# A change to a kernel

A Trainium2 kernel in raw Bass. Each change is traced through the code before it is run; then its result is given, and at the end why.

## The inputs

From the reference program:

~~~python
kernel_name = 'mk_perceiver_d1_seqx_r4_0feb3e'
~~~

The reference program's inputs, by name, type and shape:

~~~text
x: float32 [16, 64, 256]
ctx_1024: float32 [16, 1601, 256]
mask_Bx1x1xS2_bk0: bool [16, 1, 1, 1601]
L0_xattn_Wq: float32 [256, 256]
L0_xattn_Wk: float32 [256, 256]
L0_xattn_Wv: float32 [256, 256]
L0_xattn_Wo: float32 [256, 256]
L0_xattn_rel_bias: float32 [16, 32]
L0_attn_W_attn: float32 [768, 256]
L0_attn_W_proj: float32 [256, 256]
L0_ffn_q_w: float32 [1024, 256]
L0_ffn_k_w: float32 [1024, 256]
L0_ffn_v_w: float32 [64, 256, 128]
L0_ffn_o_w: float32 [64, 128, 256]
L0_ffn_sel_v_w: float32 [64, 256]
L0_ffn_sel_o_w: float32 [64, 256]
L0_ffn_route_scale: float32 [1]
~~~

## The kernel

This version passes the check below. Parts that the changes do not touch are left out, as marked.

~~~python
import math
from contextlib import ExitStack
import numpy as np
import concourse.bass as bass
from concourse import mybir
F32 = mybir.dt.float32
F32R = mybir.dt.float32r
BF16 = mybir.dt.bfloat16
U8 = mybir.dt.uint8
ALU = mybir.AluOpType
ACT = mybir.ActivationFunctionType
AX = mybir.AxisListType
P = 128
B, TQ, DM = 16, 64, 256
TOK = B * TQ
NT = TOK // P
KT = DM // P
H, DK = 16, 16
HT = P // DK
# ... lines 20 to 23 left out
NC = len(CHUNKS)
# ... lines 25 to 27 left out
EPS = 1e-5
# ... lines 29 to 38 left out
def constants():
# ... lines 40 to 49 left out
    alibi = slopes[None, :, None] * dist[:, None, :]
    alibi = np.where((dist <= 0)[:, None, :], alibi, np.float32(-1e30)).reshape(TQ, H * TQ)
# ... lines 52 to 60 left out
def tok_rows(par):
    return slice(TQ * par, TQ * par + TQ)
def layer_norm_steps(v, x, stats, mv, rstd, xn, step, nc_scalar=None):
    for n in range(NT):
        v.bn_stats(stats[:, n, :], x[:, n, :]).then_inc(step, 1)
    v.wait_ge(step, NT)
    for n in range(NT):
        v.bn_aggr(mv[:, n, :], stats[:, n, :]).then_inc(step, 1)
    v.wait_ge(step, 2 * NT)
    v.tensor_scalar(rstd[:, :], mv[:, :, 1], EPS, None, ALU.add).then_inc(step, 1)
def prologue(nc, d, s, sb, sem):
    xn, xnT = s["xn"], s["xnT"]
    psW, psS, psO = s["psW"], s["psS"], s["psO"]
# ... lines 74 to 77 left out
    xn_ready = sem("pro_xn")
    turned = sem("pro_turned")
    xnT_out = sem("pro_xnT")
    q_full = sem("pro_q")
    q_out = sem("pro_q_out")
# ... lines 83 to 99 left out
    stats = sb("stats", [P, NT, 6], F32)
    mv = sb("mv", [P, NT, 2], F32)
    rstd = sb("rstd", [P, NT], F32)
# ... lines 103 to 117 left out
    wo_view = d["xWoT"].rearrange("(g j e) n -> j e g n", j=4, e=DK)
    NL = 16 * (len(dma_list) + 4)
    with nc.Block() as block:
        @block.sync
        def _(sp):
            for dst, src in dma_list:
                sp.dma_start(dst, src).then_inc(loads, 16)
            sp.wait_ge(consts, 1)
            for j in range(4):
                sp.dma_start(s["woP"][32 * j:32 * j + DK, :, :], wo_view[j]).then_inc(loads, 16)
            sp.wait_ge(loads, NL)
        @block.gpsimd
        def _(pool):
            pool.memset(s["woP"][:, :, :], 0.0).then_inc(consts, 1)
            pool.memset(s["ctx"][:, 1, :, CSPAN[-1][1]:CSPAN[-1][1] + 1], 0.0).then_inc(consts, 1)
            for par in range(2):
                pool.memset(s["V"][par][:, :, :, DK:DK + 1], 1.0).then_inc(consts, 1)
            pool.wait_ge(loads, NL)
            pool.tensor_copy(s["identb"][:, :], s["ident"][:, :]).then_inc(consts, 1)
            pool.wait_ge(w_hi, 1)
            pool.tensor_tensor(s["wL"][:, :, :, :], wkv[:, :, :, :], s["wH"][:, :, :, :].bitcast(F32), ALU.subtract)\
                .then_inc(consts, 1)
        @block.vector
        def _(v):
# ... lines 142 to 144 left out
            layer_norm_steps(v, s["x1"], stats, mv, rstd, xn, ln)
# ... lines 146 to 157 left out
                v.tensor_scalar(xn[:, n, :], s["x1"][:, n, :], mv[:, n, 0:1], rstd[:, n:n + 1],
                                ALU.subtract, ALU.mult).then_inc(xn_ready, 1)
# ... lines 160 to 178 left out
        def _(act):
            act.wait_ge(loads, NL)
            act.activation(s["wH"][:, :, :, :], wkv[:, :, :, :], ACT.Copy).then_inc(w_hi, 1)
            act.wait_ge(ln, 2 * NT + 1)
            act.activation(rstd[:, :], rstd[:, :], ACT.Sqrt).then_inc(root, 1)
        @block.tensor
        def _(pe):
# ... lines 186 to 214 left out
            for i in range(4):
                pe.wait_ge(q_out, 8)
# ... lines 217 to 224 left out
def cross_attention(nc, d, s, sb, sem):
    psS, psW, psO = s["psS"], s["psW"], s["psO"]
    ctx = s["ctx"]
    V = s["V"]
# ... lines 229 to 239 left out
    mx = [sb(f"mx{i}", [P, H // 2, NC + 1], F32) for i in range(2)]
# ... lines 241 to 244 left out
    PTR = 3
    pT = sb("pT", [P, PTR, H * TQ], F32)
    oT = sb("oT", [P, DM], F32)
    oR = sb("oR", [P, DM], F32)
    oN = oR
    x1 = s["x1"]
# ... lines 251 to 265 left out
    s_full = sem("s_full")
    s_read = sem("s_read")
    added = sem("added")
    pv_done = sem("pv_done")
    o_out = sem("o_out")
    d_full = sem("d_full")
# ... lines 272 to 277 stand in the diff
    SLOTS = [((0, 1, 2), (3, 4, 5), (6, 7, 8), (9, 10, 11))] + 3 * [((0, 1, 2, 3), (4, 5, 6, 7), (8, 9, 10, 11))]
    def exps(b, t):
        return SB * b + t + 2
    def adds(b, t):
        return 15 * b + (2 * t + 2 if t < 2 else t + 3)
    def at_least(eng, sm, value):
        if not (isinstance(value, int) and value <= 0):
            eng.wait_ge(sm, value)
    def wait_apart(eng, sm, value):
        eng.wait_ge(sm, value)
        eng.sem_inc(waited, 1)
# ... lines 289 to 297 left out
        bank = psW[:, u % 3, :]
# ... lines 299 to 328 left out
    def pe_shift(pe, b, par):
# ... lines 330 to 335 left out
        mm.then_inc(s_full, 1)
    def buf(t):
        return 0 if t == 0 else (t + 1) % 2
    def pe_scores(pe, b, par, t):
# ... lines 340 to 347 left out
        for g in range(HG):
            o = psS[0:kw, buf(t), g * 256:g * 256 + 256]
            for i, q in enumerate((qh, ql)):
                mm = pe.matmul(o, kHL[par][:, g, a:a + kw], q[par][:, g, :], start=(i == 0), stop=(i == 1),
                               skip_group_check=True)
        mm.then_inc(s_full, 1)
    def pe_values(pe, b, par, t):
# ... lines 355 to 358 left out
        for h in range(H):
            r, g = 32 * (h % 4), h // 4
            mm = pe.matmul(psO[r:r + DK + 1, g * TQ:g * TQ + TQ], V[par][0:kw, t, h, :],
                           pT[0:kw, t % PTR, h * TQ:h * TQ + TQ], start=(t == 0 and g == 0), stop=(t == NKT - 1),
                           skip_group_check=True)
        mm.then_inc(pv_done, 1)
    def pe_denominators(pe, b):
        pe.wait_ge(o_out, b + 1)
        pe.matmul(psO[:, 256:512], s["den_rows"][:, :], oT[:, :], start=True, stop=True,
                  skip_group_check=True).then_inc(d_full, 1)
# ... lines 369 to 424 left out
    def act_step(act, j, par, prep, main, fin, ahead):
# ... lines 426 to 428 left out
        for c in range(NC):
            for i, t in enumerate(CHUNKS[c]):
                if main and t == 0:
                    act.wait_ge(s_full, SB * b + 2)
                    act.activation(shift[:, :], psS[:, 1, :], ACT.Copy).then_inc(s_read, 1)
# ... lines 434 to 445 left out
    def dve_use(v, j, par, c, u):
        n = j * NC + c
        k0, w = CSPAN[c]
        if u < 2:
            w = width(c)
            for g in range(2):
                rows, other = slice(64 * g, 64 * g + 64), slice(64 - 64 * g, 128 - 64 * g)
                v.wait_ge(k_hi, 4 * n + 2 * u + g + 1)
                v.tensor_tensor(kHL[par][other, 2 * u + g, k0:k0 + w], psW[rows, u, 0:w],
                                kHL[par][rows, 2 * u + g, k0:k0 + w].bitcast(F32), ALU.subtract).then_inc(k_lo, 1)
        elif u >= 4:
# ... lines 457 to 459 left out
            if c == 0:
                v.tensor_tensor_reduce(bank[:, 0:NEAR], bank[:, 0:NEAR], near[:, p, :], 1.0, -3e38,
                                       ALU.add, ALU.max, mx[par][:, p, 0:1])
                v.tensor_tensor_reduce(bank[:, NEAR:w], bank[:, NEAR:w], mneg[par][:, NEAR:w], 1.0, -3e38,
                                       ALU.add, ALU.max, mx[par][:, p, 1:2]).then_inc(maxed, 1)
            else:
                v.tensor_tensor_reduce(bank[:, 0:w], bank[:, 0:w], mneg[par][:, k0:k0 + w], 1.0, -3e38,
                                       ALU.add, ALU.max, mx[par][:, p, c + 1:c + 2]).then_inc(maxed, 1)
    def dve_add(v, b, t):
# ... lines 469 to 471 left out
        v.wait_ge(s_full, SB * b + (1 if t == 0 else t + 2))
        o = psS[0:kw, buf(t), :]
        v.tensor_tensor(o, o, shift[0:kw, :], ALU.add).then_inc(added, 1)
        if t < 2:
            v.wait_ge(added, 15 * b + 2 * t + 1)
            v.tensor_tensor(o, o, s["dT"][0:kw, t, :], ALU.add).then_inc(added, 1)
    def dve_step(v, j, par, prep, main, fin, ahead, tile):
        f, b = j - 2, j - 1
        if fin:
            v.wait_ge(pv_done, NKT * (f + 1))
            v.tensor_copy(oT[:, :], psO[:, 0:DM]).then_inc(o_out, 1)
        for c in range(NC):
            for i, t in enumerate(CHUNKS[c]):
                if t == 1 and fin:
                    v.wait_ge(d_full, f + 1)
                    v.reciprocal(oR[:, :], psO[:, 256:512]).then_inc(o_step, 1)
                    v.wait_ge(o_step, 2 * f + 1)
                    v.tensor_tensor(oN[:, :], oT[:, :], oR[:, :], ALU.mult).then_inc(o_step, 1)
# ... lines 490 to 495 stand in the diff
                    if t == 0:
                        v.wait_ge(near_ready, j + 1)
                    for u in SLOTS[c][i]:
                        dve_use(v, j, par, c, u)
        if prep:
            k = 5 * j
            v.wait_ge(maxed, 32 * (j + 1))
            v.tensor_reduce(cm[:, :], mx[par][:, :, :], AX.X, ALU.max).then_inc(c_step, 1)
            v.wait_ge(c_step, k + 1)
            v.tensor_scalar(cm[:, :], cm[:, :], -1.0, None, ALU.mult).then_inc(c_step, 1)
# ... lines 506 to 508 left out
            v.tensor_tensor(cr[:, :], cm[:, :], cv[par][:, :, 0], ALU.subtract).then_inc(c_step, 1)
# ... lines 510 to 518 left out
    def pool_step(pool, j, par, ahead, half):
# ... lines 520 to 524 left out
        pool.tensor_scalar(mneg[par][:, :], m8[par][:, :], -1.0, NEG, ALU.add, ALU.mult).then_inc(mneg_ready, 1)
        pool.wait_ge(mneg_ready, j + 1)
        pool.tensor_tensor(near[:, :, :], s["dN"][:, :, :],
                           mneg[par][:, 0:NEAR].unsqueeze(1).to_broadcast([P, H // 2, NEAR]), ALU.add).then_inc(near_ready, 1)
        if late:
            pool.wait_ge(s_full, SB * (j - 1))
# ... lines 531 to 538 left out
        pool.tensor_tensor(ql[par][:, :, :], qb[:, :, :], qh[par][:, :, :].bitcast(F32), ALU.subtract).then_inc(q_ready, 1)
        if late:
            wait_apart(pool, s_read, SB * (j - 1))
        pool.tensor_copy(mc[par][:, :, :, :], s["mcols"][:, :, :, bass.ds(j, 1)]).then_inc(mc_ready, 1)
# ... lines 543 to 546 left out
    def sp_step(sp, j, par):
        late = not (isinstance(j, int) and j < 2)
        if late:
            sp.wait_ge(mneg_ready, j - 1)
        for c in range(NC):
# ... lines 552 to 555 left out
            if c == 0:
                sp.dma_start(m8[par][:, :], d["mask"][bass.ds(j, 1), :].to_broadcast([P, TK])).then_inc(mask_in[par], 16)
    def run(eng, step):
        step(eng, 0, 0, 0)
        step(eng, 1, 1, 0)
        with eng.Fori(0, B // 2 - 2) as i:
            step(eng, 2 * i + 2, 0, i + 1)
            step(eng, 2 * i + 3, 1, i + 1)
        for j in range(B - 2, B + 2):
            step(eng, j, j % 2, j // 2)
# ... lines 566 to 569 left out
    with nc.Block() as block:
        @block.sync
        def _(sp):
            run(sp, lambda e, j, par, half: parts(j)[0] and sp_step(e, j, par))
        @block.gpsimd
        def _(pool):
            run(pool, lambda e, j, par, half: parts(j)[0] and pool_step(e, j, par, parts(j)[3], half))
        @block.scalar
        def _(act):
            run(act, lambda e, j, par, half: act_step(e, j, par, *parts(j)))
        @block.vector
        def _(v):
            run(v, lambda e, j, par, half: dve_step(e, j, par, *parts(j), half - 1))
# ... lines 583 to 749 stand in the diff
    sp.dma_start(s["oraw"][par][:, :], d["ow"][bass.ds(h, 1), :, :].rearrange("a p f -> (a p) f")).then_inc(s["o_in"][par], 16)
def switch_head(nc, d, s, sb, ps, sem):
    x, ident = s["x2"], s["ident"]
    psV = ps("f_psV", [P, 4, 512])
    psU = ps("f_psU", [P, 2, 512])
    psC = ps("f_psC", [P, 2, 512])
    bankU = [psU[:, 0, :], psU[:, 1, :], psC[:, 0, :]]
# ... lines 757 to 763 stand in the diff
    NG = 2 * NT * 2
    gate = sb("f_gate", [P, FH, NT, 2, FE], F32)
    qkw, sel = s["qkw"], s["sel"]
    SCALE = 1.0 / math.sqrt(FP)
    vH, vL = [[sb(f"f_v{n}0", [P, KT, FE * FP], F32R)] for n in "HL"]
    oH, oL = [[sb(f"f_o{n}0", [P, FE * DM], F32R)] for n in "HL"]
    whi_v, whi_o = sem("f_whi_v"), sem("f_whi_o")
    wlo_v, wlo_o = sem("f_wlo_v"), sem("f_wlo_o")
    def piece(kind, par, q):
        if kind == "v":
            k, c = q // 2, slice(512 * (q % 2), 512 * (q % 2) + 512)
            return vH[par][:, k, c], vL[par][:, k, c], s["vraw"][par][:, k, c]
        c = slice(512 * q, 512 * q + 512)
        return oH[par][:, c], oL[par][:, c], s["oraw"][par][:, c]
    def act_cut(act, h, par, kind, q):
        if q == 0:
            act.wait_ge(s[f"{kind}_in"][par], 16 * (h // 2 + 1) if isinstance(h, int) else 8 * (h - par) + 16)
            if not (isinstance(h, int) and h < 2):
                act.wait_ge({"v": v_full, "o": u_full}[kind], {"v": 16, "o": 32}[kind] * (h - 1))
        hi, lo, raw = piece(kind, par, q)
        act.activation(hi, raw, ACT.Copy).then_inc({"v": whi_v, "o": whi_o}[kind], 1)
    def pool_cut(pool, h, par, kind, q):
        pool.wait_ge({"v": whi_v, "o": whi_o}[kind], 4 * h + q + 1)
        hi, lo, raw = piece(kind, par, q)
        pool.tensor_tensor(lo, raw, hi.bitcast(F32), ALU.subtract).then_inc({"v": wlo_v, "o": wlo_o}[kind], 1)
    xn_ready = sem("f_xn")
    x_turned = sem("f_x_turned")
    xs_ready = sem("f_xs_ready")
# ... lines 792 to 795 left out
    zeroed = sem("f_zeroed")
    qkw_hi = sem("f_qkw_hi")
    qkw_lo = sem("f_qkw_lo")
    qk_full = sem("f_qk_full")
    qk_out = sem("f_qk_out")
    s_full = sem("f_s_full")
    e_step = sem("f_e_step")
    p_ready = sem("f_p")
    den_read = sem("f_den_read")
    g_step = sem("f_g_step")
    t_full = sem("f_t_full")
    t_out = sem("f_t_out")
    GS = 22
    with ExitStack() as first:
        def sbf(name, shape, dt=F32):
            return first.enter_context(nc.sbuf_tensor(name, shape, dt))
        xn = sbf("f_xn_rows", [P, NT, DM])
        xs = sbf("f_xs", [P, KT, TOK])
# ... lines 814 to 816 left out
        E = sbf("f_E", [P, NT, TQ])
        pf = [sbf(f"f_pf{i}", [P, NT, P]) for i in range(2)]
        mx = sbf("f_mx", [P, NT])
# ... lines 820 to 825 left out
        def flat(a):
            return a.rearrange("p g e -> p (g e)")
        with nc.Block() as block:
            @block.gpsimd
            def _(pool):
                for i in range(2):
                    pool.memset(pf[i][:, :, :], 0.0).then_inc(zeroed, 1)
                def weights(h, par):
                    pool.wait_ge(qkw_hi, h + 1)
                    pool.tensor_tensor(wL[par][:, :, :], qkw[:, :, bass.ds(h, 1), :].rearrange("p k a f -> p (k a) f"),
                                       wH[par][:, :, :].bitcast(F32), ALU.subtract).then_inc(qkw_lo, 1)
                for i in range(4):
                    k, c = i // 2, slice(512 * (i % 2), 512 * (i % 2) + 512)
                    pool.wait_ge(xh_ready, i + 1)
                    pool.tensor_tensor(xL[:, k, c], xs[:, k, c], xH[:, k, c].bitcast(F32), ALU.subtract).then_inc(xl_ready, 1)
                weights(0, 0)
                weights(1, 1)
                for kind in "vo":
                    for q in range(4):
                        pool_cut(pool, 0, 0, kind, q)
                with pool.Fori(0, FH // 2 - 1) as i:
                    weights(2 * i + 2, 0)
                    weights(2 * i + 3, 1)
            @block.vector
            def _(v):
# ... lines 851 to 865 left out
                def gates(i, part):
                    count = [0 if part == 0 else 9]
                    def step(op):
                        count[0] += 1
                        op.then_inc(g_step, 1)
                        v.wait_ge(g_step, GS * i + count[0])
# ... lines 872 to 910 left out
            def _(act):
# ... lines 912 to 966 left out
            def _(pe):
# ... lines 968 to 983 left out
                def queries_keys(h, par):
                    pe.wait_ge(qkw_lo, h + 1)
                    for i in range(4):
# ... lines 987 to 992 left out
                        mm.then_inc(qk_full, 1)
                def turn(h, par):
                    pe.wait_ge(p_ready, 2 * h + 2)
                    for i in range(2):
                        if not (isinstance(h, int) and h == 0):
                            pe.wait_ge(t_out, 2 * (h - 1) + i + 1)
                        for n in range(4):
                            mm = pe.transpose(psU[:, i, n * P:n * P + P], pf[par][:, 4 * i + n, :], ident[:, :])
                        mm.then_inc(t_full, 1)
                def scores(h, par):
# ... lines 1003 to 1005 left out
                    else:
                        pe.wait_ge(e_step, 2 * (h - 1))
# ... lines 1008 to 1012 left out
                    mm.then_inc(s_full, 1)
# ... lines 1014 to 1032 left out
    part = sb("f_part", [P, 2, 2, DM], F32)
    acc = sb("f_acc", [P, NT, 2, DM], F32)
    v_full = sem("f_v_full")
    v_step = sem("f_v_step")
    c_full = sem("f_c_full")
    c_hi = sem("f_c_hi")
    c_lo = sem("f_c_lo")
    u_full = sem("f_u_full")
    u_step = sem("f_u_step")
    part_ready = sem("f_part_ready")
    acc_step = sem("f_acc_step")
    summed = sem("f_summed")
# ... lines 1045 to 1052 stand in the diff
        with eng.Fori(0, FH // 2 - 2) as i:
            head(2 * i + 2, 0, True)
            head(2 * i + 3, 1, True)
        head(FH - 2, 0, True)
        head(FH - 1, 1, False)
    def follower(h, par, t):
        return (h, par, t + 1) if t + 1 < NT else (h + 1, 1 - par, 0)
    def gate_of(h, t, w, e):
        return gate[:, bass.ds(h, 1), t, w, e:e + 1].rearrange("p a e -> p (a e)")
    with nc.Block() as block:
        @block.sync
        def _(sp):
            def reload(h, par):
                sp.wait_ge(wlo_v, 4 * (h - 1))
                sp.wait_ge(wlo_o, 4 * (h - 1))
                load_experts(sp, d, s, h, par)
            with sp.Fori(0, FH // 2 - 1) as i:
                reload(2 * i + 2, 0)
                reload(2 * i + 3, 1)
        @block.gpsimd
        def _(pool):
            pool.memset(acc[:, :, :, :], 0.0).then_inc(acc_step, 1)
            def add(i, t, x):
                pool.wait_ge(part_ready, 4 * i + 2 * x + 2)
                pool.wait_ge(acc_step, 2 * i + x + 1)
                pool.tensor_tensor(acc[:, t, :, :], acc[:, t, :, :], part[:, x, :, :], ALU.add).then_inc(acc_step, 1)
            def head(h, par, more):
                for t in range(NT):
                    i, r = NT * h + t, t % 2
                    pool.wait_ge(c_hi, 2 * i + 2)
                    if known(i, 2):
                        pool.wait_ge(u_full, 4 * (i - 1))
                    pool.tensor_tensor(cL[:, r, :], cf[:, r, :], cH[:, r, :].bitcast(F32), ALU.subtract).then_inc(c_lo, 1)
                    if known(i, 1):
                        add(i - 1, (t - 1) % NT, 1)
                    if more:
                        for kind, q in PIECES[t]:
                            pool_cut(pool, h + 1, 1 - par, kind, q)
                    add(i, t, 0)
            heads(pool, head)
            add(NT * FH - 1, NT - 1, 1)
        @block.scalar
        def _(act):
            def head(h, par, more):
                for t in range(NT):
                    i, r = NT * h + t, t % 2
                    act.wait_ge(c_full, i + 1)
                    if known(i, 2):
                        act.wait_ge(u_full, 4 * (i - 1))
                    act.activation(cH[:, r, :], bankC, ACT.Copy).then_inc(c_hi, 1)
                    if known(i, 2):
                        act.wait_ge(c_lo, i - 1)
                    act.activation(cf[:, r, :], bankC, ACT.Copy).then_inc(c_hi, 1)
                    if more:
                        for kind, q in PIECES[t]:
                            act_cut(act, h + 1, 1 - par, kind, q)
                    for x in range(2):
                        k = 2 * x + 1
                        act.wait_ge(u_full, 4 * i + k + 1)
                        if known(i, 1):
                            act.wait_ge(acc_step, 2 * (i - 1) + x + 2)
                        for e in range(2):
                            act.activation(part[:, x, e, :], bankU[k % 3][:, e * DM:e * DM + DM], ACT.Copy,
                                           scale=gate_of(h, t, 1, 2 * k + e)).then_inc(part_ready, 1)
            heads(act, head)
        @block.vector
        def _(v):
# ... lines 1120 to 1183 left out
        def _(pe):
            def values(h, par, t, x):
# ... lines 1186 to 1194 left out
                mm.then_inc(v_full, 1)
# ... lines 1196 to 1233 left out
def build(nc, d, out, stages=3):
    with ExitStack() as whole:
        def sem(name):
            return whole.enter_context(nc.semaphore(name))
        def keep(name, shape, dt):
            return whole.enter_context(nc.sbuf_tensor(name, shape, dt))
# ... lines 1240 to 1245 stand in the diff
            s["psS"] = st.enter_context(nc.psum_tensor("psS", [P, 2, 1024], F32))
            s["psW"] = st.enter_context(nc.psum_tensor("psW", [P, 3, 512], F32))
            s["psO"] = st.enter_context(nc.psum_tensor("psO", [P, 512], F32))
            s["identb"] = sb("identb", [P, P], BF16)
            s["head_rows"] = sb("head_rows", [P, 4], F32)
            s["den_rows"] = sb("den_rows", [P, P], F32)
            s["wH"] = sb("wH", [P, 2, KT, DM], F32R)
            s["wL"] = sb("wL", [P, 2, KT, DM], F32R)
            s["woP"] = sb("woP", [P, 4, DM], F32)
            s["qD"] = sb("qD", [P, 4, TOK], F32)
            s["dT"] = sb("dT", [P, 2, H * TQ], F32)
            s["dN"] = sb("dN", [P, H // 2, NEAR], BF16)
            s["ctx"] = sb("ctx", [P, 2, KT, 512], F32)
            s["mcols"] = sb("mcols", [P, 2, NKT, B], F32)
            s["V"] = [sb(f"V{i}", [P, NKT, H, DK + 1], F32) for i in range(2)]
            with ExitStack() as pro:
                def sbp(name, shape, dt):
                    return pro.enter_context(nc.sbuf_tensor(name, shape, dt))
                s["xn"] = sbp("xn", [P, NT, DM], F32)
                s["xnT"] = sbp("xnT", [P, KT, TOK], F32)
                prologue(nc, d, s, sbp, sem)
            cross_attention(nc, d, s, sb, sem)
        with ExitStack() as st:
            def sb(name, shape, dt):
                return st.enter_context(nc.sbuf_tensor(name, shape, dt))
            loads = sem("late_loads")
            s["x2"] = sb("x2", [P, NT, DM], F32)
            s["vraw"] = [sb(f"vraw{i}", [P, KT, FE * FP], F32) for i in range(2)]
            s["oraw"] = [sb(f"oraw{i}", [P, FE * DM], F32) for i in range(2)]
            s["qkw"] = sb("qkw", [P, KT, FH, 2 * FP], F32)
            s["sel"] = sb("sel", [P, KT, 2 * FH * FE], F32)
            s["rank"] = sb("rank", [P, FE], F32)
            s["route"] = sb("route", [P, 1], F32)
            sa = ExitStack()
# ... lines 1280 to 1300 stand in the diff
                (s["route"][:, :], d["route"].rearrange("(a b) -> a b", a=1).to_broadcast([P, 1])),
                (s["qkw"][:, :, :, :], d["qkT"].rearrange("(k p) h f -> p k h f", p=P)),
# ... lines 1303 to 1314 stand in the diff
                        sp.dma_start(dst, src).then_inc(s["ffn_loads"], 16)
                    for h in range(2):
                        load_experts(sp, d, s, h, h)
            with sa:
                self_attention(nc, d, s, sba, lambda n, sh: sa.enter_context(nc.psum_tensor(n, sh, F32)), sem)
            if stages == 3:
                with ExitStack() as sf:
                    switch_head(nc, d, s, lambda n, sh, dt: sf.enter_context(nc.sbuf_tensor(n, sh, dt)),
                                lambda n, sh: sf.enter_context(nc.psum_tensor(n, sh, F32)), sem)
            wrote = sem("wrote")
            with nc.Block() as block:
                @block.sync
                def _(sp):
                    sp.dma_start(out.rearrange("(n p) f -> p n f", p=P), s["x2"][:, :, :])\
                      .then_inc(wrote, 16)
                    sp.wait_ge(wrote, 16)
def layout(i):
    import numpy as _np
    C = _np.ascontiguousarray
# ... lines 1334 to 1339 stand in the diff
        "ctxT": C(_np.asarray(i["ctx_1024"]).transpose(0, 2, 1)),
        "mask": _np.asarray(i["mask_Bx1x1xS2_bk0"]).reshape(B, TK),
        "xWqD": C(_np.stack(2 * [_np.asarray(i["L0_xattn_Wq"]).T.reshape(DM, 4, 64)], axis=2).reshape(DM, 4, P)),
# ... lines 1343 to 1349 stand in the diff
    ins.update(constants())
    return ins
def kernel(**inputs):
    import concourse.bacc as _bacc
    from concourse import mybir as _mybir
    from concourse.bass_utils import run_bass_kernel_spmd as _run
# ... lines 1356 to 1360 left out
    out = nc.dram_tensor("out_0", (TOK, DM), F32, kind="ExternalOutput").ap()
# ... lines 1362 to 1364 left out
~~~

## The check

Each version is built for the chip and then run in the instruction-level simulator with its race detector on. The run must end, and the outputs must be finite and agree with the reference within bounds. A version can fail by a data race, a semaphore race, a deadlock, NaN or inf, wrong values, a read of memory that it has not written, or a refusal by the build. The simulator fills memory that was never written with NaN and refuses most reads of bytes that still belong to an earlier tile.

## Change 1, to the kernel above

~~~diff
--- before.py
+++ after.py
@@ -272,6 +272,7 @@
     o_step = sem("o_step")
     y_full = sem("y_full")
     y_out = sem("y_out")
+    rows_done = sem("rows_done")
     waited = sem("waited")
     SB = NKT + 1
     HI, LO = s["wH"], s["wL"]
@@ -490,6 +491,10 @@
                     v.wait_ge(y_full, f + 1)
                     v.tensor_tensor(x1[tok_rows(par), tile, :], psO[tok_rows(par), 256:512],
                                     x1[tok_rows(par), tile, :], ALU.add).then_inc(y_out, 1)
+                    if par == 1:
+                        v.wait_ge(y_out, f + 1)
+                        v.bn_stats(s["stats1"][:, bass.ds(tile, 1), :].rearrange("p a f -> p (a f)"),
+                                   x1[:, bass.ds(tile, 1), :].rearrange("p a f -> p (a f)")).then_inc(rows_done, 1)
                 if main:
                     dve_add(v, b, t)
                 if prep:
@@ -583,167 +588,257 @@
         @block.tensor
         def _(pe):
             run(pe, lambda e, j, par, half: pe_step(e, j, par, *parts(j)))
-def norm_stats(nc, x, mv, rstd, sb, sem, tag):
-    stats = sb(f"{tag}_stats", [P, NT, 6], F32)
+def norm_finish(nc, stats, mv, rstd, sem, tag):
     step = sem(f"{tag}_norm_step")
     root = sem(f"{tag}_norm_root")
     with nc.Block() as block:
         @block.vector
         def _(v):
-            layer_norm_steps(v, x, stats, mv, rstd, None, step)
+            for n in range(NT):
+                v.bn_aggr(mv[:, n, :], stats[:, n, :]).then_inc(step, 1)
+            v.wait_ge(step, NT)
+            v.tensor_scalar(rstd[:, :], mv[:, :, 1], EPS, None, ALU.add).then_inc(step, 1)
             v.wait_ge(root, 1)
             v.reciprocal(rstd[:, :], rstd[:, :]).then_inc(step, 1)
         @block.scalar
         def _(act):
-            act.wait_ge(step, 2 * NT + 1)
+            act.wait_ge(step, NT + 1)
             act.activation(rstd[:, :], rstd[:, :], ACT.Sqrt).then_inc(root, 1)
+def known(i, least):
+    return not isinstance(i, int) or i >= least
 def self_attention(nc, d, s, sb, ps, sem):
     x1, x2, ident = s["x1"], s["x2"], s["ident"]
-    psX = ps("a_psX", [P, 512])
-    psQ = ps("a_psQ", [P, 512])
-    psK = ps("a_psK", [P, 512])
-    psV = ps("a_psV", [P, 512])
-    psA = ps("a_psA", [P, 1024])
-    psT = ps("a_psT", [P, 2, 512])
+    psP = ps("a_ps", [P, 8, 512])
     mv = sb("a_mv", [P, NT, 2], F32)
     rstd = sb("a_rstd", [P, NT], F32)
-    norm_stats(nc, x1, mv, rstd, sb, sem, "a")
-    xn = sb("a_xn", [P, DM], F32)
-    xs = sb("a_xs", [P, KT, P], F32)
-    qs = sb("a_qs", [P, KT, P], F32)
-    kbd = sb("a_kbd", [P, 2, KT, 512], F32)
-    V = sb("a_V", [P, H, DK + 1], F32)
-    E = sb("a_E", [P, H, TQ], F32)
-    mx = sb("a_mx", [P, H], F32)
-    pf = sb("a_pf", [P, H, P], F32)
-    pT = kbd.rearrange("p b m c -> p (b m c)").rearrange("p (h q) -> p h q", h=H)
-    oR = sb("a_oR", [P, 512], F32)
-    flat = E.rearrange("p h k -> p (h k)")
-    oT, oN = flat[:, 0:512], flat[:, 512:1024]
-    w = s["wattn"]
-    ready = sem("a_ready")
+    norm_finish(nc, s["stats1"], mv, rstd, sem, "a")
+    PAIRS = H // 2
+    xn = sb("a_xn", [P, NT, DM], F32)
+    xs = sb("a_xs", [P, KT, TOK], F32)
+    qT = sb("a_qT", [P, KT, TOK], F32)
+    kT = sb("a_kT", [P, KT, TOK], F32)
+    Vc = sb("a_Vc", [P, NT, 2, P], F32)
+    VB = sb("a_VB", [P, 2, 2, PAIRS, 2 * DK], F32)
+    w, wproj = s["wattn"], s["wproj"]
+    zeroed = sem("a_zeroed")
     xn_ready = sem("a_xn")
     x_turned = sem("a_x_turned")
-    xs_ready = sem("a_xs")
-    q_full, k_full, v_full = sem("a_q_full"), sem("a_k_full"), sem("a_v_full")
-    qv_ready = sem("a_qv")
+    xs_act, xs_dve = sem("a_xs_act"), sem("a_xs_dve")
+    qk_full = sem("a_qk_full")
+    q_out, k_out = sem("a_q_out"), sem("a_k_out")
+    v_full = sem("a_v_full")
+    v_act, v_dve = sem("a_v_act"), sem("a_v_dve")
+    with nc.Block() as block:
+        @block.gpsimd
+        def _(pool):
+            pool.memset(VB[:, :, :, :, :], 0.0).then_inc(zeroed, 1)
+        @block.vector
+        def _(v):
+            for n in range(NT):
+                v.tensor_scalar(xn[:, n, :], x1[:, n, :], mv[:, n, 0:1], rstd[:, n:n + 1], ALU.subtract, ALU.mult)\
+                 .then_inc(xn_ready, 1)
+            for i in (1, 3):
+                v.wait_ge(x_turned, i + 1)
+                v.tensor_copy(xs[:, i // 2, 512:1024], psP[:, i, :]).then_inc(xs_dve, 1)
+            for i in range(4):
+                v.wait_ge(qk_full, 4 + i + 1)
+                v.tensor_copy(kT[:, i // 2, 512 * (i % 2):512 * (i % 2) + 512], psP[:, i, :]).then_inc(k_out, 1)
+            for n in range(1, NT, 2):
+                v.wait_ge(v_full, n + 1)
+                v.tensor_copy(Vc[:, n, :, :].rearrange("p b f -> p (b f)"), psP[:, (4 + n) % 8, 0:DM]).then_inc(v_dve, 1)
+        @block.scalar
+        def _(act):
+            for i in (0, 2):
+                act.wait_ge(x_turned, i + 1)
+                act.activation(xs[:, i // 2, 0:512], psP[:, i, :], ACT.Copy).then_inc(xs_act, 1)
+            for i in range(4):
+                act.wait_ge(qk_full, i + 1)
+                act.activation(qT[:, i // 2, 512 * (i % 2):512 * (i % 2) + 512], psP[:, 4 + i, :], ACT.Copy).then_inc(q_out, 1)
+            for n in range(0, NT, 2):
+                act.wait_ge(v_full, n + 1)
+                act.activation(Vc[:, n, :, :].rearrange("p b f -> p (b f)"), psP[:, (4 + n) % 8, 0:DM], ACT.Copy).then_inc(v_act, 1)
+        @block.tensor
+        def _(pe):
+            for i in range(4):
+                for n in range(4):
+                    t = 4 * (i % 2) + n
+                    if i < 2:
+                        pe.wait_ge(xn_ready, t + 1)
+                    mm = pe.transpose(psP[:, i, n * P:n * P + P], xn[:, t, (i // 2) * P:(i // 2) * P + P], ident[:, :])
+                mm.then_inc(x_turned, 1)
+            pe.wait_ge(s["attn_loads"], s["attn_loads_total"])
+            pe.wait_ge(xs_act, 2)
+            pe.wait_ge(xs_dve, 2)
+            for g in range(8):
+                f0, c = (g // 2) * P, slice(512 * (g % 2), 512 * (g % 2) + 512)
+                for k in range(KT):
+                    mm = pe.matmul(psP[:, (4 + g) % 8, :], w[:, k, f0:f0 + P], xs[:, k, c], start=(k == 0), stop=(k == KT - 1))
+                mm.then_inc(qk_full, 1)
+            for n in range(NT):
+                if n < 4:
+                    pe.wait_ge(q_out, n + 1)
+                else:
+                    pe.wait_ge(k_out, n - 3)
+                for b in range(2):
+                    for r in range(2):
+                        for k in range(KT):
+                            mm = pe.matmul(psP[tok_rows(r), (4 + n) % 8, b * P:b * P + P], xs[:, k, n * P + b * TQ:n * P + b * TQ + TQ],
+                                           w[:, k, 2 * DM + r * P:2 * DM + r * P + P], start=(k == 0), stop=(k == KT - 1),
+                                           skip_group_check=True)
+                mm.then_inc(v_full, 1)
+    psA = psP[:, 0:2, :].rearrange("p a c -> p (a c)")
+    psT, psO, psY = psP[:, 2:4, :], psP[:, 4, 0:2 * P], psP[:, 5, 0:DM]
+    qs = sb("a_qs", [P, 2, KT, P], F32)
+    kbd = [sb(f"a_kbd{i}", [P, 2, KT, 512], F32) for i in range(2)]
+    E = sb("a_E", [P, 2, H, TQ], F32)
+    mx = sb("a_mx", [P, H], F32)
+    rs = sb("a_rs", [P, 2, H], F32)
+    pT = sb("a_pT", [P, 2, PAIRS, P], F32)
+    oT = sb("a_oT", [P, 2, KT, P], F32)
     kbd_ready = sem("a_kbd_ready")
+    qs_ready = sem("a_qs")
+    vb_ready = sem("a_vb")
     s_full = sem("a_s_full")
     e_step = sem("a_e_step")
     p_ready = sem("a_p")
+    r_step = sem("a_r_step")
+    n_ready = sem("a_n")
     t_full = sem("a_t_full")
-    t_out_act = sem("a_t_out_act")
-    t_out_dve = sem("a_t_out_dve")
+    t_out = sem("a_t_out")
     o_full = sem("a_o_full")
-    o_step = sem("a_o_step")
-    d_full = sem("a_d_full")
+    o_out = sem("a_o_out")
     y_full = sem("a_y_full")
     y_out = sem("a_y_out")
+    def run(eng, step):
+        step(0, 0)
+        step(1, 1)
+        with eng.Fori(0, NT // 2 - 2) as i:
+            step(2 * i + 2, 0)
+            step(2 * i + 3, 1)
+        for n in range(NT - 2, NT + 2):
+            step(n, n % 2)
+    def has(n, back):
+        return not isinstance(n, int) or 0 <= n - back < NT
+    def row(a, n):
+        return a[:, bass.ds(n, 1), :].rearrange("p a f -> p (a f)")
     with nc.Block() as block:
         @block.gpsimd
         def _(pool):
-            pool.memset(pf[:, :, :], 0.0).then_inc(ready, 1)
-            pool.memset(V[:, :, :], 1.0).then_inc(ready, 1)
+            def keys(n, r):
+                if known(n, 2):
+                    pool.wait_ge(s_full, n - 1)
+                for b in range(2):
+                    for m in range(KT):
+                        op = pool.tensor_tensor(kbd[r][:, b, m, :].rearrange("p (h k) -> p h k", h=HT),
+                                                kT[:, m, bass.ds(n * P + b * TQ, TQ)].unsqueeze(1).to_broadcast([P, HT, TQ]),
+                                                s["head_rows2"][:, :].unsqueeze(2).to_broadcast([P, HT, TQ]), ALU.mult)
+                op.then_inc(kbd_ready, 1)
+            def step(n, r):
+                if has(n, 1):
+                    pool.wait_ge(r_step, 2 * n)
+                    e = E[:, 1 - r, :, :]
+                    pool.tensor_tensor(e, e, rs[:, 1 - r, :].unsqueeze(2).to_broadcast([P, H, TQ]), ALU.mult).then_inc(n_ready, 1)
+                if has(n, -1):
+                    keys(n + 1, 1 - r)
+            keys(0, 0)
+            run(pool, step)
         @block.vector
         def _(v):
-            v.memset(psV[:, :], 0.0).then_inc(ready, 1)
+            def step(n, r):
+                if has(n, 1):
+                    v.wait_ge(p_ready, n)
+                    v.tensor_reduce(rs[:, 1 - r, :], E[:, 1 - r, :, :], AX.X, ALU.add).then_inc(r_step, 1)
+                    v.wait_ge(r_step, 2 * n - 1)
+                    v.reciprocal(rs[:, 1 - r, :], rs[:, 1 - r, :]).then_inc(r_step, 1)
+                if has(n, 0):
+                    v.wait_ge(s_full, n + 1)
+                    if known(n, 2):
+                        v.wait_ge(t_full, 2 * n - 2)
+                    v.scalar_tensor_tensor(out=E[:, r, :, :].rearrange("p h k -> p (h k)"), in0=psA, scalar=DK ** -0.5,
+                                           in1=s["alibi"][:, :], op0=ALU.mult, op1=ALU.add).then_inc(e_step, 1)
+                    v.wait_ge(e_step, 3 * n + 1)
+                    v.tensor_reduce(mx[:, :], E[:, r, :, :], AX.X, ALU.max).then_inc(e_step, 1)
+                    v.wait_ge(e_step, 3 * n + 2)
+                    v.tensor_tensor(E[:, r, :, :], E[:, r, :, :], mx[:, :].unsqueeze(2).to_broadcast([P, H, TQ]), ALU.subtract)\
+                     .then_inc(e_step, 1)
+                if has(n, 2):
+                    v.wait_ge(y_full, n - 1)
+                    v.tensor_tensor(row(x2, n - 2), psY, row(x1, n - 2), ALU.add).then_inc(y_out, 1)
+                    v.wait_ge(y_out, n)
+                    v.bn_stats(row(s["stats2"], n - 2), row(x2, n - 2))
             v.wait_ge(s["attn_loads"], s["attn_loads_total"])
-            with v.Fori(0, NT) as n:
-                xn_n = x1[:, bass.ds(n, 1), :].rearrange("p a f -> p (a f)")
-                v.tensor_scalar(xn[:, :], xn_n, mv[:, bass.ds(n, 1), 0:1].rearrange("p a b -> p (a b)"),
-                                rstd[:, bass.ds(n, 1)], ALU.subtract, ALU.mult).then_inc(xn_ready, 1)
-                v.wait_ge(k_full, n + 1)
-                for b in range(2):
-                    for m in range(KT):
-                        v.tensor_tensor(kbd[:, b, m, :].rearrange("p (h k) -> p h k", h=HT),
-                                        psK[:, m * P + b * TQ:m * P + b * TQ + TQ].unsqueeze(1).to_broadcast([P, HT, TQ]),
-                                        s["head_rows2"][:, :].unsqueeze(2).to_broadcast([P, HT, TQ]), ALU.mult)\
-                         .then_inc(kbd_ready, 1)
-                v.wait_ge(s_full, n + 1)
-                v.scalar_tensor_tensor(out=E.rearrange("p h k -> p (h k)"), in0=psA[:, :], scalar=DK ** -0.5,
-                                       in1=s["alibi"][:, :], op0=ALU.mult, op1=ALU.add).then_inc(e_step, 1)
-                v.wait_ge(e_step, 3 * n + 1)
-                v.tensor_reduce(mx[:, :], E[:, :, :], AX.X, ALU.max).then_inc(e_step, 1)
-                v.wait_ge(e_step, 3 * n + 2)
-                v.tensor_tensor(E[:, :, :], E[:, :, :], mx[:, :].unsqueeze(2).to_broadcast([P, H, TQ]), ALU.subtract)\
-                 .then_inc(e_step, 1)
-                for i in (1, 3):
-                    v.wait_ge(t_full, 4 * n + i + 1)
-                    v.tensor_copy(pT[:, 4 * i:4 * i + 4, :].rearrange("p h q -> p (h q)"), psT[:, i % 2, :]).then_inc(t_out_dve, 1)
-                v.wait_ge(o_full, n + 1)
-                v.tensor_copy(oT[:, :], psV[:, :]).then_inc(o_step, 1)
-                v.wait_ge(d_full, n + 1)
-                v.reciprocal(oR[:, :], psX[:, :]).then_inc(o_step, 1)
-                v.wait_ge(o_step, 3 * n + 2)
-                v.tensor_tensor(oN[:, :], oT[:, :], oR[:, :], ALU.mult).then_inc(o_step, 1)
-                v.wait_ge(y_full, n + 1)
-                v.tensor_tensor(x2[:, bass.ds(n, 1), :].rearrange("p a f -> p (a f)"), psQ[:, 0:DM], xn_n, ALU.add)\
-                 .then_inc(y_out, 1)
+            v.sem_inc(y_out, 1)
+            run(v, step)
         @block.scalar
         def _(act):
-            act.wait_ge(ready, 3)
-            with act.Fori(0, NT) as n:
-                act.wait_ge(x_turned, n + 1)
-                act.activation(xs.rearrange("p k t -> p (k t)"), psX[:, 0:2 * P], ACT.Copy).then_inc(xs_ready, 1)
-                act.wait_ge(q_full, n + 1)
-                act.activation(qs.rearrange("p k t -> p (k t)"), psQ[:, 0:2 * P], ACT.Copy).then_inc(qv_ready, 1)
-                act.wait_ge(v_full, n + 1)
-                act.activation(V[:, :, 0:DK], psT[:, 0, 0:DM].rearrange("p (h e) -> p h e", e=DK), ACT.Copy).then_inc(qv_ready, 1)
-                act.wait_ge(e_step, 3 * n + 3)
-                for b in range(2):
-                    act.activation(pf[tok_rows(b), :, b * TQ:b * TQ + TQ], E[tok_rows(b), :, :], ACT.Exp).then_inc(p_ready, 1)
-                for i in (0, 2):
-                    act.wait_ge(t_full, 4 * n + i + 1)
-                    act.activation(pT[:, 4 * i:4 * i + 4, :].rearrange("p h q -> p (h q)"), psT[:, i % 2, :], ACT.Copy)\
-                       .then_inc(t_out_act, 1)
+            def queries(n, r):
+                if known(n, 2):
+                    act.wait_ge(s_full, n - 1)
+                act.activation(qs[:, r, :, :], qT[:, :, bass.ds(n * P, P)], ACT.Copy).then_inc(qs_ready, 1)
+            def step(n, r):
+                if has(n, -1):
+                    queries(n + 1, 1 - r)
+                if has(n, 0):
+                    if known(n, 2):
+                        act.wait_ge(o_full, n - 1)
+                    for h in range(2):
+                        act.activation(VB[tok_rows(h), r, :, :, h * DK:h * DK + DK],
+                                       Vc[tok_rows(h), bass.ds(n, 1), :, :].rearrange("p a b (g e) -> p (a b) g e", e=DK),
+                                       ACT.Copy).then_inc(vb_ready, 1)
+                if has(n, 2):
+                    act.wait_ge(o_full, n - 1)
+                    act.activation(oT[:, r, :, :].rearrange("p m q -> p (m q)"), psO, ACT.Copy).then_inc(o_out, 1)
+                if has(n, 1):
+                    for i in range(2):
+                        act.wait_ge(t_full, 2 * n - 1 + i)
+                        act.activation(pT[:, 1 - r, 4 * i:4 * i + 4, :].rearrange("p g q -> p (g q)"), psT[:, i, :], ACT.Copy)\
+                           .then_inc(t_out, 1)
+                if has(n, 0):
+                    act.wait_ge(e_step, 3 * n + 3)
+                    e = E[:, r, :, :].rearrange("p h k -> p (h k)")
+                    act.activation(e, e, ACT.Exp).then_inc(p_ready, 1)
+            act.wait_ge(zeroed, 1)
+            queries(0, 0)
+            run(act, step)
         @block.tensor
         def _(pe):
-            pe.wait_ge(ready, 3)
-            pe.wait_ge(s["attn_loads"], s["attn_loads_total"])
-            with pe.Fori(0, NT) as n:
-                pe.wait_ge(xn_ready, n + 1)
-                for k in range(KT):
-                    mm = pe.transpose(psX[:, k * P:k * P + P], xn[:, k * P:k * P + P], ident[:, :])
-                mm.then_inc(x_turned, 1)
-                pe.wait_ge(xs_ready, n + 1)
-                for ps_out, f0, full in ((psQ, 0, q_full), (psK, DM, k_full)):
+            def step(n, r):
+                if has(n, 0):
+                    pe.wait_ge(kbd_ready, n + 1)
+                    pe.wait_ge(qs_ready, n + 1)
+                    if known(n, 1):
+                        pe.wait_ge(e_step, 3 * n - 2)
+                    for b in range(2):
+                        for m in range(KT):
+                            mm = pe.matmul(psA[tok_rows(b), m * 512:m * 512 + 512], qs[:, r, m, b * TQ:b * TQ + TQ],
+                                           kbd[r][:, b, m, :], start=True, stop=True, skip_group_check=True)
+                    mm.then_inc(s_full, 1)
+                if has(n, 2):
+                    pe.wait_ge(t_out, 2 * n - 2)
+                    pe.wait_ge(vb_ready, 2 * n - 2)
+                    for b in range(2):
+                        for p in range(PAIRS):
+                            row0 = 2 * DK * (p % 4)
+                            c = (p // 4) * P + b * TQ
+                            mm = pe.matmul(psO[row0:row0 + 2 * DK, c:c + TQ], VB[:, r, b, p, :], pT[:, r, p, b * TQ:b * TQ + TQ],
+                                           start=True, stop=True, skip_group_check=True)
+                    mm.then_inc(o_full, 1)
+                if has(n, 1):
+                    pe.wait_ge(n_ready, n)
+                    for i in range(2):
+                        if known(n, 2):
+                            pe.wait_ge(t_out, 2 * n - 3 + i)
+                        for p in range(4 * i, 4 * i + 4):
+                            mm = pe.transpose(psT[:, i, (p % 4) * P:(p % 4) * P + P],
+                                              E[:, 1 - r, 2 * p:2 * p + 2, :].rearrange("p h k -> p (h k)"), ident[:, :])
+                        mm.then_inc(t_full, 1)
+                if has(n, 2):
+                    pe.wait_ge(o_out, n - 1)
+                    pe.wait_ge(y_out, n - 1)
                     for m in range(KT):
-                        for k in range(KT):
-                            mm = pe.matmul(ps_out[:, m * P:m * P + P], w[:, k, f0 + m * P:f0 + m * P + P], xs[:, k, :],
-                                           start=(k == 0), stop=(k == KT - 1), skip_group_check=True)
-                    mm.then_inc(full, 1)
-                for k in range(KT):
-                    mm = pe.matmul(psT[:, 0, 0:DM], xs[:, k, :], w[:, k, 2 * DM:3 * DM], start=(k == 0), stop=(k == KT - 1))
-                mm.then_inc(v_full, 1)
-                pe.wait_ge(qv_ready, 2 * n + 2)
-                pe.wait_ge(kbd_ready, 4 * n + 4)
-                for b in range(2):
-                    for m in range(KT):
-                        mm = pe.matmul(psA[tok_rows(b), m * 512:m * 512 + 512], qs[:, m, b * TQ:b * TQ + TQ],
-                                       kbd[:, b, m, :], start=True, stop=True)
-                mm.then_inc(s_full, 1)
-                pe.wait_ge(p_ready, 2 * n + 2)
-                for i in range(4):
-                    if i == 2:
-                        pe.wait_ge(t_out_act, 2 * n + 1)
-                    if i == 3:
-                        pe.wait_ge(t_out_dve, 2 * n + 1)
-                    for h in range(4 * i, 4 * i + 4):
-                        mm = pe.transpose(psT[:, i % 2, (h % 4) * P:(h % 4) * P + P], pf[:, h, :], ident[:, :])
-                    mm.then_inc(t_full, 1)
-                pe.wait_ge(t_out_act, 2 * n + 2)
-                pe.wait_ge(t_out_dve, 2 * n + 2)
-                for h in range(H):
-                    r, g = 32 * (h % 4), h // 4
-                    mm = pe.matmul(psV[r:r + DK + 1, g * P:g * P + P], V[:, h, :], pT[:, h, :], start=(g == 0), stop=True,
-                                   skip_group_check=True)
-                mm.then_inc(o_full, 1)
-                pe.wait_ge(o_step, 3 * n + 1)
-                pe.matmul(psX[:, :], s["den_rows2"][:, :], oT[:, :], start=True, stop=True).then_inc(d_full, 1)
-                pe.wait_ge(o_step, 3 * n + 3)
-                for g in range(4):
-                    mm = pe.matmul(psQ[:, 0:DM], oN[:, g * P:g * P + P], s["wprojP"][:, g, :], start=(g == 0), stop=(g == 3))
-                mm.then_inc(y_full, 1)
+                        mm = pe.matmul(psY, oT[:, r, m, :], wproj[:, m, :], start=(m == 0), stop=(m == KT - 1))
+                    mm.then_inc(y_full, 1)
+            run(pe, step)
 def load_experts(sp, d, s, h, par):
     sp.dma_start(s["vraw"][par][:, :, :], d["vw"].rearrange("(k p) h f -> p k h f", p=P)[:, :, bass.ds(h, 1), :]
                  .rearrange("p k a f -> p (k a) f")).then_inc(s["v_in"][par], 16)
@@ -757,7 +852,7 @@
     bankC = psC[:, 1, 0:P]
     mv = sb("f_mv", [P, NT, 2], F32)
     rstd = sb("f_rstd", [P, NT], F32)
-    norm_stats(nc, x, mv, rstd, sb, sem, "f")
+    norm_finish(nc, s["stats2"], mv, rstd, sem, "f")
     pT = sb("f_pT", [P, FH, NT, P], F32)
     xH = sb("f_xH", [P, KT, TOK], F32R)
     xL = sb("f_xL", [P, KT, TOK], F32R)
@@ -1045,8 +1140,6 @@
     PIECES = [[], [("v", 0)], [("v", 1)], [("v", 2)], [("v", 3), ("o", 0)], [("o", 1)], [("o", 2)], [("o", 3)]]
     assert len(PIECES) == NT
     x2 = s["x2"]
-    def known(i, least):
-        return not isinstance(i, int) or i >= least
     def heads(eng, head):
         head(0, 0, True)
         head(1, 1, True)
@@ -1240,6 +1333,8 @@
         s = {}
         s["ident"] = keep("ident", [P, P], F32)
         s["x1"] = keep("x1", [P, NT, DM], F32)
+        s["stats1"] = keep("stats1", [P, NT, 6], F32)
+        s["stats2"] = keep("stats2", [P, NT, 6], F32)
         with ExitStack() as st:
             def sb(name, shape, dt):
                 return st.enter_context(nc.sbuf_tensor(name, shape, dt))
@@ -1280,21 +1375,17 @@
             def sba(name, shape, dt):
                 return sa.enter_context(nc.sbuf_tensor(name, shape, dt))
             s["wattn"] = sba("wattn", [P, KT, 3 * DM], F32)
-            s["wprojP"] = sba("wprojP", [P, 4, DM], F32)
+            s["wproj"] = sba("wproj", [P, KT, DM], F32)
             s["alibi"] = sba("alibi", [P, H * TQ], F32)
             s["head_rows2"] = sba("head_rows2", [P, HT], F32)
-            s["den_rows2"] = sba("den_rows2", [P, P], F32)
-            zeroed = sem("wproj_zeroed")
             s["attn_loads"], s["ffn_loads"] = sem("attn_loads"), sem("ffn_loads")
             s["v_in"], s["o_in"] = [[sem(f"{n}_in{i}") for i in range(2)] for n in "vo"]
             first = [
                 (s["wattn"][:, :, :], d["aWT"].rearrange("(k p) f -> p k f", p=P)),
                 (s["alibi"][:, :], d["c_alibi"]),
                 (s["head_rows2"][:, :], d["c_head_rows"]),
-                (s["den_rows2"][:, :], d["c_den_rows"]),
+                (s["wproj"][:, :, :], d["aPT"].rearrange("(k p) n -> p k n", p=P)),
             ]
-            wo_view = d["aPT"].rearrange("(g j e) n -> j e g n", j=4, e=DK)
-            first += [(s["wprojP"][32 * j:32 * j + DK, :, :], wo_view[j]) for j in range(4)]
             late = [
                 (s["sel"][:, :, :], d["selT"].rearrange("(k p) f -> p k f", p=P)),
                 (s["rank"][:, :], d["c_rank"].to_broadcast([P, FE])),
@@ -1303,12 +1394,8 @@
             ]
             s["attn_loads_total"], s["ffn_loads_total"] = 16 * len(first), 16 * len(late)
             with nc.Block() as block:
-                @block.gpsimd
-                def _(pool):
-                    pool.memset(s["wprojP"][:, :, :], 0.0).then_inc(zeroed, 1)
                 @block.sync
                 def _(sp):
-                    sp.wait_ge(zeroed, 1)
                     for dst, src in first:
                         sp.dma_start(dst, src).then_inc(s["attn_loads"], 16)
                     for dst, src in late:
@@ -1334,6 +1421,8 @@
     v = _np.asarray(i["L0_ffn_v_w"]).reshape(FH, FE, DM, FP).transpose(2, 0, 1, 3).reshape(DM, FH, FE * FP)
     o = _np.asarray(i["L0_ffn_o_w"]).reshape(FH, FE, FP, DM).transpose(0, 2, 1, 3).reshape(FH, FP, FE * DM)
     sel = _np.stack([_np.asarray(i[f"L0_ffn_sel_{n}_w"]).reshape(FH, FE, DM) for n in "vo"], axis=1).reshape(2 * FH * FE, DM)
+    aw = _np.asarray(i["L0_attn_W_attn"]).T
+    av = aw[:, 2 * DM:].reshape(DM, H // 2, 2, DK).transpose(0, 2, 1, 3).reshape(DM, DM)
     qk = _np.concatenate([_np.asarray(i[f"L0_ffn_{n}_w"]).reshape(FH, FP, DM) for n in "qk"], axis=1)
     ins = {
         "x": _np.asarray(i["x"]).reshape(TOK, DM),
@@ -1343,7 +1432,7 @@
         "xWkT": C(_np.asarray(i["L0_xattn_Wk"]).T),
         "xWvT": C(_np.asarray(i["L0_xattn_Wv"]).T), "xWoT": C(_np.asarray(i["L0_xattn_Wo"]).T),
         "rbT": C(_np.asarray(i["L0_xattn_rel_bias"]).T),
-        "aWT": C(_np.asarray(i["L0_attn_W_attn"]).T), "aPT": C(_np.asarray(i["L0_attn_W_proj"]).T),
+        "aWT": C(_np.concatenate([aw[:, 0:2 * DM], av], axis=1)), "aPT": C(_np.asarray(i["L0_attn_W_proj"]).T),
         "qkT": C(qk.transpose(2, 0, 1)),
         "vw": C(v), "ow": C(o), "selT": C(sel.T), "route": C(_np.asarray(i["L0_ffn_route_scale"])),
     }
~~~

### Trace

1. The hunks, in order.
 - Cross attention: semaphore `rows_done`, and for par 1 a `bn_stats` into `stats1[tile]`.
 - `norm_stats` becomes `norm_finish`, which aggregates ready stats. `known` moves to module level.
 - Self attention: one PSUM tensor `psP` of 8 banks. Block 1 makes xs, qT, kT and Vc. Block 2 is a pipeline of depth three with doubled qs, kbd, E, rs, pT, oT and VB.
 - Switch head: `norm_finish` on `stats2`, local `known` removed.
 - `build`: stats1 and stats2 kept, `wproj` [P,2,256] replaces `wprojP`, the zeroing and its wait go, `den_rows2` goes.
 - `layout`: V columns of `aWT` become (parity, pair, e).

2. `bn_stats` in cross attention. Does it see both halves of the rows? f = j-2 and tile = half-1. At j=3: f=1, tile=0. At j=2i+3: f=2i+1, tile=i. At j=17: f=15, tile=7. Par 0 wrote rows 0-63 one step earlier. `v.wait_ge(y_out, f + 1)` counts both writes, including the one just issued, so the same-engine read is guarded. All eight slots are filled. `rows_done` is never waited on; stats1 is read after the Block ends.

3. Does a Block end order engines? The final block's `sp.dma_start(out..., s["x2"])` has no wait on the writers of x2, and the version before passes. So a Block end orders the engines' compute and waits that came before it. That also serves `bn_stats` into stats2, which has no increment, and `head_rows2`: in block 1 PE waits for `attn_loads` in full, and Pool reads it only in block 2.

4. `norm_finish`: 8 `bn_aggr`, wait 8, `tensor_scalar` makes 9; ScalarE waits `NT + 1` = 9. The reciprocal waits on root. The removed `bn_stats` and their wait are replaced by the stats from earlier blocks.

5. Block 1 banks. Transposes fill banks 0-3; ScalarE reads 0 and 2, VectorE 1 and 3, each after `x_turned` i+1. PE waits xs_act 2 and xs_dve 2, so all four are read before g=4..7 reuse them. g=0..7 goes to banks 4,5,6,7,0,1,2,3. q is read from 4+i after qk_full i+1, k from bank i after 5+i. V tile n goes to (4+n)%8: n=0 needs q_out 1 (bank 4), n=4 needs k_out 1 (bank 0), n=7 needs k_out 4 (bank 3). Each wait names the reader of that bank.

6. V groups share a bank: four groups (b, r), each with `start=(k == 0)`. Is a partial sum cut off? Each group finishes both k before the next begins, and the Trainium skill's PSUM page says that `first_mm` clears bits, not data. A later start at b=1 leaves the b=0 columns intact. Closed.

7. Layout of V. `av` reshapes (pair, parity, e) to (parity, pair, e). Output rows 64r hold the tokens of batch b with parity r. The VB copy for h takes rows 64h into columns 16h:16h+16, shape [64,2,8,16] on both sides; the rest stays zero from Pool's memset, ordered by the Block end and `zeroed`.

8. Values. The transpose of E for pair p gives rows (parity, key) and columns (b, q). `matmul(psO[row0:row0+32, c:c+TQ], VB, pT)` gives channel 32p+16·parity+e at row 32(p%4), m=p//4. That matches `aPT` as "(k p) n". Scores: kbd masks channels per head, so column m*512+64h+k is head 8m+h. E is divided by its sum before the transpose, so the old denominator matmul is not needed.

9. Pipeline n = 0,1,(2..5),6,7,8,9. `has(8,0)` and `has(9,1)` are false, `has(9,2)` is true, `has(7,-1)` is false. Symbolic n=2..5 has every part valid.

10. PE at n=2: kbd_ready 3, qs_ready 3, e_step 4 (first op of item 1, so psA is read). PV(0): t_out 2, vb_ready 2. Transposes(1): n_ready 2, t_out 1 and 2 (item 0 out of psT). y(0): o_out 1, y_out 1. Is y_out 1 reachable before any result? `v.sem_inc(y_out, 1)` supplies it. At n=3 y_out 2 means item 0's read of psY is done. VectorE's own wait `y_out, n` equals 2 after item 0: correct with the offset. The sem_inc comes before every engine increment on the same queue, so no wait has two possible suppliers.

11. Reuse of doubled buffers at n=4 (r=0).
 - E[0]: VectorE waits t_full 6, items 0-2 transposed.
 - qs[1] and kbd[1] for item 5: s_full 4, item 3 scored.
 - VB[0]: o_full 3, item 2 consumed.
 - pT[1] for item 3: the same o_full 3 covers PV(1).
 - oT[0] for item 2: o_full 3 follows y(0) on PE, and matmuls complete in program order.
 - psO: PE waited o_out 2 at step 3 before PV(2).

12. rs has no direct wait before `tensor_reduce(rs[:, 1 - r, :])`. Can Pool still be reading it? At n=3 rs[0] was read for item 0. VectorE's step 2 waited t_full 2; PE issued those transposes after n_ready 1, Pool's completion. At n=8, step 7 waited t_full 12, covering item 5. Ordered by that chain. mx is written after e_step 3n+1, beyond the previous subtraction's 3n.

13. Deadlock? PE step n needs keys(n) from Pool step n-1, which follows normalise(n-2), from VectorE step n-1's start and exp(n-2) in ScalarE step n-2. ScalarE step n needs PV(n-2), which needs pT from its step n-1; then transposes(n-1), from exp(n-1) in step n-1; then e_step from VectorE step n, needing scores(n). VectorE y(n-2) needs oT(n-2), issued before ScalarE's exp(n). No edge returns. Tail n=9: PE needs t_out 16, vb_ready 16, o_out 8, y_out 8; all are supplied.

14. Pool's keys issue four ops and only the last increments. They write disjoint regions; by the GPSIMD page of the Trainium skill each core starts an instruction after finishing its share of the one before, and completion needs all eight. The last one's increment therefore follows the others' shares.

15. Legality. Pool operands are VB, kT, head_rows2, kbd, E, rs: all SBUF. VectorE's instructions take at most one PSUM input. Matmul widths are at most 512. psP takes 16 KiB, all of PSUM, after cross attention's stack is closed. SBUF in self attention: about 94.5 KB for its own tiles; vraw and oraw are 32 KB, x1 and x2 16 KB, and qkw's FH stands in left-out lines, with ample margin. The other phases grow by 384 bytes or less; their totals cannot be formed. Removed names `den_rows2` and `wprojP` have no printed reader left.

16. Weighing: no fault was met. The riskiest access is the reuse of rs without a direct wait, closed by `v.wait_ge(t_full, 2 * n - 2)` through `pe.wait_ge(n_ready, n)`. What remains is the uncounted Pool and stats2 writes and the sizes in unseen lines. The forecast is that it passes.

Verdict before the run: it passes the check (chance of passing: 84 in 100).

### Result

The version passed the check.

## Why change 1 passed

A near version failed with a data race:

~~~text
PsumBankConflict: PSUM bank conflict (core 0): PE WRITE(a_ps) and the earlier DVE READ(a_ps) both use PSUM bank 5, partitions 0-31, and nothing orders them: the earlier instruction is DVE instruction #2061 and engine PE is only synchronized with DVE instructions through #2060.
Prior Instruction I-7607 : DVE TensorTensor wait:S[a_y_full]>=7 out=[dt.float32@x2_set+1536:[[2048, 128], [1, 256]]] in=[dt.float32@a_ps_set+2560:[[4096, 128], [1, 256]], dt.float32@x1_set+1536:[[2048, 128], [1, 256]]] op=AluOpType.add  update:S[a_y_out]++1
[cut]
~~~

From that version to this one:

~~~diff
--- before.py
+++ after.py
@@ -765,7 +765,8 @@
                     v.wait_ge(y_full, n - 1)
                     v.tensor_tensor(row(x2, n - 2), psY, row(x1, n - 2), ALU.add).then_inc(y_out, 1)
-                    v.wait_ge(y_out, n - 1)
+                    v.wait_ge(y_out, n)
                     v.bn_stats(row(s["stats2"], n - 2), row(x2, n - 2))
             v.wait_ge(s["attn_loads"], s["attn_loads_total"])
+            v.sem_inc(y_out, 1)
             run(v, step)
         @block.scalar
@@ -834,4 +835,5 @@
                 if has(n, 2):
                     pe.wait_ge(o_out, n - 1)
+                    pe.wait_ge(y_out, n - 1)
                     for m in range(KT):
                         mm = pe.matmul(psY, oT[:, r, m, :], wproj[:, m, :], start=(m == 0), stop=(m == KT - 1))
~~~

The easiest place to break is `psY`, one bank (`psP[:, 5, 0:DM]`) for all items. PE writes y(n-2) in step n, and VectorE reads the previous item there one step earlier.

Through n=8 a chain orders this even without a direct wait. PE's `pe.wait_ge(n_ready, n)` follows `r_step` of VectorE's step n, which is issued after the read in step n-1. At n=9 `has(n, 1)` is false, so that wait is absent, and `n_ready` 8 covers only the head of VectorE's step 8. The read of item 6 comes later in that step.

The near version's message fits exactly: the read waits `a_y_full` >= 7 (n=8), its x2 offset 1536 is item 6, and PE is synchronised only through #2060. The PE write is therefore y(7).

Here `pe.wait_ge(y_out, n - 1)` asks for 8 at n=9, which is the initial 1 plus seven reads. `v.sem_inc(y_out, 1)` lets the first PE wait, 1 at n=2, pass, and VectorE's own wait moves to `n`.

The deciding rule, that two engines may not touch one PSUM bank and quadrant unordered, stands in the message and in the Trainium skill's PSUM page.

The trace in hindsight. The forecast was right. Step 10 decided it: it found that `y_out` 2 at n=3 means item 0 has left `psY`, and step 13 counted `y_out` 8 in the tail. Step 16 ranked rs as the riskiest access, while the near run failed at `psY`. Step 3 inferred the ordering at a Block end from the output DMA, and step 15 left the size of qkw to unseen lines. The build settles the size; in the simulator the pass settles the ordering at a Block end, and the uncounted `bn_stats` and Pool writes; on a chip they are not run.

To carry over. When a pipelined loop reuses one PSUM bank, check the drain steps separately: a reader may be ordered only through a wait of a stage that is skipped there. When an initial increment offsets a semaphore, recount every wait on it.
